# A change to a kernel

A Trainium2 kernel in raw Bass. Each change is traced through the code before it is run; then its result is given, and at the end why.

## The inputs

The reference program's inputs, by name, type and shape:

~~~text
x: float32 [1250, 512]
src: int32 [41250]
dst: int32 [41250]
edge_attr_512: float32 [41250, 512]
L0_gnn_virt_h: float32 [1, 512]
L0_gnn_virt_edge_index: int32 [2, 1]
L0_gnn_Wq: float32 [512, 512]
L0_gnn_Wk: float32 [512, 512]
L0_gnn_Wv: float32 [512, 512]
L0_gnn_bn_gamma: float32 [512]
L0_gnn_bn_beta: float32 [512]
L0_mix_w_qkv: float32 [512, 1536]
L0_mix_w_out: float32 [512, 512]
L0_mix_b_out: float32 [512]
L0_ffn_gate_w: float32 [8, 512]
L0_ffn_w1: float32 [8, 512, 128]
L0_ffn_b1: float32 [8, 128]
L0_ffn_w2: float32 [8, 128, 512]
L0_ffn_b2: float32 [8, 512]
L0_ffn_sw1: float32 [512, 512]
L0_ffn_sb1: float32 [512]
L0_ffn_sw2: float32 [512, 512]
L0_ffn_sb2: float32 [512]
L1_gnn_Wm: float32 [512, 512]
L1_gnn_bm: float32 [512]
L1_gnn_Wu: float32 [512, 1024]
L1_gnn_bu: float32 [512]
L1_gnn_gamma: float32 [512]
L1_gnn_beta: float32 [512]
L1_mix_qkv_w: float32 [1536, 512]
L1_mix_qkv_b: float32 [1536]
L1_mix_out_w: float32 [512, 512]
L1_mix_out_b: float32 [512]
L1_mix_ln_gamma: float32 [512]
L1_mix_ln_beta: float32 [512]
L1_ffn_attn_w: float32 [512, 1]
L1_ffn_attn_b: float32 [1]
L1_ffn_gate_w: float32 [512, 8]
L1_ffn_gate_b: float32 [8]
L1_ffn_w1: float32 [8, 512, 256]
L1_ffn_b1: float32 [8, 256]
L1_ffn_w2: float32 [8, 256, 512]
L1_ffn_b2: float32 [8, 512]
~~~

## The kernel

This version passes the check below. Parts that the changes do not touch are left out, as marked.

~~~python
import concourse.bass as bass
from concourse import mybir
from contextlib import ExitStack
import numpy as np
F32 = mybir.dt.float32
F32R = mybir.dt.float32r
BF16 = mybir.dt.bfloat16
FP16 = mybir.dt.float16
I32 = mybir.dt.int32
U32 = mybir.dt.uint32
U16 = mybir.dt.uint16
ALU = mybir.AluOpType
ACT = mybir.ActivationFunctionType
AX = mybir.AxisListType
ds = bass.ds
N = 1250
D = 512
# ... lines 18 to 20 left out
P = 125
NT = N // P
NP = NT // 2
KT = D // 128
EC = 128
GC = 6
# ... lines 27 to 30 left out
EPS = 1e-5
class Kernel:
    def __init__(self, nc, ctx):
        self.nc, self.ctx = nc, ctx
        self.banks = ctx.enter_context(nc.psum_tensor("banks", [128, 8, 512], F32))
        self.sems = []
    def sem(self, name):
        self.sems.append(self.nc.alloc_semaphore(name=name))
        return self.sems[-1]
    def clear(self):
        self.nc.clear_and_free_semaphores(self.sems)
        self.nc.all_engine_barrier()
# ... lines 43 to 49 stand in the diff
        def sb(name, shape, dt):
            return ctx.enter_context(nc.sbuf_tensor(name, shape, dt))
        SW = 418
        idx_i = sb("idx_i", [128, 2, G * GC], I32)
# ... lines 54 to 71 left out
        ct = sb("ct", [128, 3 * SW], F32)
# ... lines 73 to 78 left out
        s_hi = [k.sem(f"s_hi{c}") for c in range(GC)]
        s_lo = [k.sem(f"s_lo{c}") for c in range(GC)]
        s_oh = [k.sem(f"s_oh{c}") for c in range(GC)]
        s_use = [k.sem(f"s_use{c}") for c in range(GC)]
# ... lines 83 to 88 stand in the diff
        block = ctx.enter_context(nc.Block())
        edge_h = edge_attr.rearrange("(c p) f -> c p f", p=EC)
        def visits(eng, t):
            v0 = eng.value_load(tab[0:1, 0, ds(t, 1)], min_val=0, max_val=NT * G)
            v1 = eng.value_load(tab[0:1, 1, ds(t, 1)], min_val=1, max_val=NT * G)
            return v0, v1
        @block.sync
        def _(sp):
            sp.dma_start(idx_i[:, 0, :], src).then_inc(s_idx, 16)
            sp.dma_start(idx_i[:, 1, :], dst).then_inc(s_idx, 16)
            sp.wait_ge(s_tab, 1)
            with sp.Fori(0, NT) as t:
                v0, v1 = visits(sp, t)
                shift = sp.value_load(tab[0:1, 2, ds(t, 1)], min_val=0, max_val=2 * NT * G)
# ... lines 103 to 109 left out
        def _(pool):
# ... lines 111 to 129 left out
            with pool.Fori(0, NT) as t:
                v0, v1 = visits(pool, t)
                with pool.Fori(v0, v1) as v:
                    for c in POOL_LO:
                        pool.wait_ge(s_hi[c], v + 1)
                        pool.wait_ge(s_use[c], v + 1)
                        pool.tensor_tensor(e_lo[:, c, :], raw[:, c, :], e_hi[:, c, :].bitcast(F32),
# ... lines 137 to 142 stand in the diff
            with act.Fori(0, NT) as t:
                v0, v1 = visits(act, t)
                with act.Fori(v0, v1) as v:
                    for c in range(GC):
                        act.wait_ge(s_raw[c], v * 16 + 16)
                        act.wait_ge(s_use[c], v + 1)
# ... lines 149 to 154 stand in the diff
                               banks[:P, 4:6, 0:4 * P])
                act.copy(counts[:, ds(t, 1), 8:NT, :].rearrange("p t a f -> p (t a f)"),
                               banks[:P, 6, 0:2 * P]).then_inc(s_tre, 1)
        @block.vector
        def _(dve):
# ... lines 160 to 164 left out
            dg = dst_f[:, :].rearrange("p (g c) -> p g c", c=GC)
            dve.tensor_reduce(gext[:, 0, :], dg, AX.X, ALU.max).then_inc(s_prep, 1)
            dve.tensor_reduce(gext[:, 1, :], dg, AX.X, ALU.min, negate=True).then_inc(s_prep, 1)
            dve.wait_ge(s_all, 1)
            dve.wait_ge(s_iota, 1)
            step = [5]
            def link(ins):
                step[0] += 1
                ins.then_inc(s_prep, 1)
                dve.wait_ge(s_prep, step[0])
# ... lines 175 to 200 left out
            with dve.Fori(0, NT) as t:
                v0, v1 = visits(dve, t)
                shift = dve.value_load(tab[0:1, 2, ds(t, 1)], min_val=0, max_val=2 * NT * G)
                with dve.Fori(v0, v1) as v:
                    g = dve.snap(nc.s_assert_within(v + shift - NT * G, 0, G - 1))
                    for c in range(GC):
                        chunk = ds(g * GC + c, 1)
                        dve.wait_ge(s_use[c], v + 1)
                        dve.tensor_scalar(oh_s[:, c, :], iota_s[:, :], src_f[:, chunk], None, ALU.is_equal)
                        tile_nodes = iota_t[:, ds(t, 1), :].rearrange("p a f -> p (a f)")
                        dve.tensor_scalar(oh_d[:, c, :], tile_nodes, dst_f[:, chunk], None, ALU.is_equal)
                        dve.tensor_scalar(oh_db[:, c, :], tile_nodes, dst_f[:, chunk], None,
                                          ALU.is_equal).then_inc(s_oh[c], 1)
                        if c not in POOL_LO:
                            dve.wait_ge(s_hi[c], v + 1)
# ... lines 216 to 221 stand in the diff
            for c in range(GC):
                pe.sem_inc(s_use[c], 1)
            pe.sem_inc(s_tr, 1)
            pe.wait_ge(s_tab, 1)
            with pe.Fori(0, NT) as t:
                v0, v1 = visits(pe, t)
                pe.wait_ge(s_ct, t + 1)
# ... lines 229 to 232 left out
                with pe.Fori(v0, v1) as v:
# ... lines 234 to 245 left out
                pe.matmul(banks[:P, 3, :], zero_b[:, 0:P], zero_b[:, :], start=False, stop=True).then_inc(s_fin, 1)
                pe.wait_ge(s_ct, t + 2)
# ... lines 248 to 252 left out
class Weights:
    def __init__(self, k, sb, name, pieces, stages=2):
        self.pieces, self.stages = [], stages
# ... lines 256 to 259 left out
        self.stage = sb(f"{name}_stage", [128, stages, STAGE], F32)
        self.s_in = [k.sem(f"s_{name}_w_in{b}") for b in range(stages)]
        self.s_hi = k.sem(f"s_{name}_w_hi")
        self.s_lo = k.sem(f"s_{name}_w_lo")
    def view(self, n):
        hi = self.pieces[n][1]
        rows, size = hi.shape[0], hi.free_size()
        flat = self.stage[:rows, n % self.stages, 0:size]
        return flat if len(hi.shape) == 2 else flat.rearrange("p (a b) -> p a b", b=hi.shape[-1])
    def load(self, sp, *chosen):
        for n, ((dram, r, rows), _, _) in enumerate(self.pieces):
            if n >= self.stages:
                sp.wait_ge(self.s_lo, n - self.stages + 1)
            if callable(dram):
                dram = dram(*chosen)
            if rows:
                dram = dram[:, r:r + rows]
            sp.dma_start(self.view(n), dram).then_inc(self.s_in[n % self.stages], 16)
    def high(self, act):
        for n, (_, hi, _) in enumerate(self.pieces):
            act.wait_ge(self.s_in[n % self.stages], 16 * (n // self.stages + 1))
            act.copy(hi, self.view(n)).then_inc(self.s_hi, 1)
    def low(self, dve):
        for n, (_, hi, lo) in enumerate(self.pieces):
            dve.wait_ge(self.s_hi, n + 1)
            dve.tensor_tensor(lo, self.view(n), hi.bitcast(F32), ALU.subtract).then_inc(self.s_lo, 1)
    def split(self, pool):
        for n, (_, hi, lo) in enumerate(self.pieces):
            pool.wait_ge(self.s_in[n % self.stages], 16 * (n // self.stages + 1))
            pool.tensor_copy(hi, self.view(n)).then_inc(self.s_hi, 1)
            pool.wait_ge(self.s_hi, n + 1)
            pool.tensor_tensor(lo, self.view(n), hi.bitcast(F32), ALU.subtract).then_inc(self.s_lo, 1)
    def wait(self, pe, pieces=None):
        pe.wait_ge(self.s_lo, pieces or len(self.pieces))
def product(pe, out, lhs, rhs, at, terms, first=True, last=True):
# ... lines 295 to 301 left out
class Normed:
    def __init__(self, k, sb, name, x, mean, rstd, ident, bank, affine=None):
        self.k, self.x, self.mean, self.rstd, self.ident, self.bank = k, x, mean, rstd, ident, bank
# ... lines 305 to 316 left out
    def rows(self, dve, i):
        pair = i % NP if isinstance(i, int) else dve.snap(self.k.nc.s_assert_within(i % NP, 0, NP - 1))
        for h in range(2):
# ... lines 320 to 323 left out
            if self.affine:
                gamma, beta = self.affine
# ... lines 326 to 331 left out
    def transposes(self, pe, i):
        for h in range(2):
            pe.wait_ge(self.s_xn, 2 * i + h + 1)
            for c in range(KT):
                ins = pe.transpose(self.k.banks[:, self.bank + h, c * P:(c + 1) * P],
                                   self.xn[:, h, c * 128:(c + 1) * 128], self.ident[:P, :P])
            ins.then_inc(self.s_xt, 1)
# ... lines 339 to 345 left out
    def low(self, dve, i):
        for h in range(2):
            dve.wait_ge(self.s_xt, 2 * i + h + 1)
            dve.wait_ge(self.s_hi, 2 * i + h + 1)
            dve.tensor_tensor(self.lo[:, :, h, :], self.psum(h), self.hi[:, :, h, :].bitcast(F32),
                              ALU.subtract).then_inc(self.s_lo, 1)
    def wait(self, pe, i):
        pe.wait_ge(self.s_lo, 2 * i + 2)
# ... lines 354 to 357 left out
def chain(eng, sem, start=0):
    n = [start]
    def link(ins):
        n[0] += 1
        ins.then_inc(sem, 1)
        eng.wait_ge(sem, n[0])
    return link
def statistics(k, name, x, mean, rstd, again=None):
    nc = k.nc
    with ExitStack() as ctx:
        stats = ctx.enter_context(nc.sbuf_tensor(f"{name}_stats", [P, NT, nc.vector.BN_STATS_DIM], F32))
        mv = ctx.enter_context(nc.sbuf_tensor(f"{name}_mv", [P, NT, 2], F32))
        var = ctx.enter_context(nc.sbuf_tensor(f"{name}_var", [P, 2, NT], F32))
        s_bn = k.sem(f"s_{name}_bn")
        s_ag = k.sem(f"s_{name}_ag")
        s_st = k.sem(f"s_{name}_st")
        s_sq = k.sem(f"s_{name}_sq")
        block = ctx.enter_context(nc.Block())
# ... lines 376 to 397 left out
        def _(act):
            act.wait_ge(s_st, 2)
            act.activation(var[:, 1, :], var[:, 0, :], ACT.Sqrt).then_inc(s_sq, 1)
            if again is not None:
                act.wait_ge(s_st, 6)
                act.activation(var[:, 1, :], var[:, 0, :], ACT.Sqrt).then_inc(s_sq, 1)
def attention_phase(k, x, y, mean, rstd, counts, ident, Wq, Wk, Wv):
    nc = k.nc
    banks = k.banks
    with ExitStack() as ctx:
        def sb(name, shape, dt):
            return ctx.enter_context(nc.sbuf_tensor(name, shape, dt))
# ... lines 410 to 412 left out
        with ExitStack() as inner:
            def sbi(name, shape, dt):
                return inner.enter_context(nc.sbuf_tensor(name, shape, dt))
# ... lines 416 to 419 left out
            late = Weights(k, sbi, "aq", [(Wq.rearrange("(c p) f -> p c f", p=128), wq[0][:], wq[1][:])])
# ... lines 421 to 432 left out
            def _(sp):
                w.load(sp)
                late.load(sp)
            @block.gpsimd
            def _(pool):
                pool.memset(vs[:, :, :, DH:DH + 1], 1.0).then_inc(s_one, 1)
                late.split(pool)
# ... lines 440 to 502 left out
        on = sb("on", [P, 2, D // 2], F32)
        xt = Normed(k, sb, "att", x, mean, rstd, ident, 0)
# ... lines 505 to 517 left out
        block = ctx.enter_context(nc.Block())
        rows = ((0, 64), (64, 128))
# ... lines 520 to 683 left out
    nc, banks = k.nc, k.banks
    with ExitStack() as ctx:
        def sb(name, shape, dt):
            return ctx.enter_context(nc.sbuf_tensor(name, shape, dt))
        row = sb("bn_row", [P, 2, D], F32)
        sq = sb("bn_sq", [P, 2, D], F32)
        inv = sb("bn_inv", [P, 3, D], F32)
        s_row = k.sem("s_bnr")
# ... lines 692 to 694 left out
        s_u = k.sem("s_bnu")
# ... lines 696 to 699 left out
        block = ctx.enter_context(nc.Block())
# ... lines 701 to 703 left out
        def _(sp):
            sp.dma_start(row[:, 0, :], gamma.partition_broadcast(P)).then_inc(s_row, 16)
            sp.dma_start(row[:, 1, :], beta.partition_broadcast(P)).then_inc(s_row, 16)
# ... lines 707 to 717 left out
        def _(act):
            with act.Fori(0, NP) as i:
                for h in range(2):
                    act.wait_ge(s_d, 2 * i + h + 1)
                    act.wait_ge(s_u, 2 * i + h + 1)
                    act.activation(sq[:, h, :], tile(y, 2 * i + h), ACT.Square).then_inc(s_s, 1)
            act.wait_ge(s_c, 1)
            act.activation(inv[:, 1, :], inv[:, 0, :], ACT.Sqrt).then_inc(s_v, 1)
# ... lines 726 to 745 left out
        def _(pool):
            with pool.Fori(0, NP) as i:
                for h in range(2):
                    pool.wait_ge(s_o, 4 * i + 3 + h)
                    pool.tensor_tensor(tile(y, 2 * i + h), tile(y, 2 * i + h), tile(x, 2 * i + h),
                                       ALU.add).then_inc(s_p, 1)
def mix_phase(k, name, x, y, mean, rstd, ident, mask, head_cols, head_rows, wqkv, qkv_b, q_cols, wout, out_b, affine=None, base=None):
    nc, banks = k.nc, k.banks
    with ExitStack() as ctx:
        def sb(nm, shape, dt):
            return ctx.enter_context(nc.sbuf_tensor(f"{name}_{nm}", shape, dt))
        def sem(nm):
            return k.sem(f"s_{name}_{nm}")
# ... lines 759 to 763 left out
        rows = sb("rows", [P, 5, D], F32)
        s_row = sem("row")
        gb = (rows[:, 3, :], rows[:, 4, :]) if affine else None
        bias = qkv_b is not None
        with ExitStack() as inner:
            def sbi(nm, shape, dt):
                return inner.enter_context(nc.sbuf_tensor(nm, shape, dt))
# ... lines 771 to 814 left out
            def _(pool):
                pool.memset(ones[:, :], 1.0).then_inc(s_one, 1)
                late.split(pool)
# ... lines 818 to 853 left out
            def _(act):
                w.high(act)
                xt.high(act, 0)
                with act.Fori(0, NP) as i:
                    for h in range(2):
# ... lines 859 to 861 left out
                        else:
                            act.wait_ge(s_kp, 2 * i + h + 1)
                            src = banks[:P, 2 + h, :]
# ... lines 865 to 942 left out
        xt = Normed(k, sb, f"{name}q", x, mean, rstd, ident, 0, gb)
# ... lines 944 to 950 left out
        block = ctx.enter_context(nc.Block())
# ... lines 952 to 1066 left out
        def _(pool):
            pool.sem_inc(s_y, 2)
            with pool.Fori(0, NP) as i:
                for h in range(2):
                    t = 2 * i + h
                    if once is not None:
                        pool.wait_ge(s_b, t + 1)
                    pool.wait_ge(s_t, t + 3)
                    pool.tensor_tensor(tile(y, t), tile(y, t), tmp[:, h, :], ALU.add).then_inc(s_y, 1)
def eps_of(name):
    return {"mix0": 1e-6, "mix1": 1e-8}[name]
def flat(a, t):
    return a[:, ds(t, 1), :].rearrange("p a f -> p (a f)")
def plain(a, b, c):
    return a[:, c, :], b[:, c, :]
def experts_phase(k, x, mean, rstd, ident, sel, gate_w, w1, sw1, w2, sw2, b1_cols, b2_rows):
    nc, banks = k.nc, k.banks
    EX, FT = 8, 12
    with ExitStack() as ctx:
        def sb(nm, shape, dt):
            return ctx.enter_context(nc.sbuf_tensor(f"moe_{nm}", shape, dt))
        def sem(nm):
            return k.sem(f"s_moe_{nm}")
# ... lines 1090 to 1101 left out
        late = Weights(k, sb, "moel", [
            (w2.rearrange("e p f -> p e f"), v2[0][:, 0:EX], v2[1][:, 0:EX]),
            (sw2.rearrange("(c p) f -> p c f", p=128), v2[0][:, EX:], v2[1][:, EX:])])
        xt = Normed(k, sb, "moex", x, mean, rstd, ident, 0)
# ... lines 1106 to 1117 left out
        s_ge = sem("ge")
        s_ct = sem("ct")
# ... lines 1120 to 1127 left out
        block = ctx.enter_context(nc.Block())
        LINKS = 22
        order = list(range(EX, FT)) + list(range(EX))
        @block.sync
        def _(sp):
            sp.dma_start(b1[:, :], b1_cols).then_inc(s_bl, 16)
            sp.dma_start(hp[0:EX, :, :].rearrange("p a b -> p (a b)"), sel[:, 0:4 * P]).then_inc(s_bl, 16)
            sp.dma_start(hr[0:EX, :, :].rearrange("p a b -> p (a b)"), sel[:, 4 * P:8 * P]).then_inc(s_bl, 16)
            sp.dma_start(g1[0:EX, 0:2, :, :].rearrange("p a b c -> p (a b c)")[:, 0:EX * 128 - 8 * P],
                         sel[:, 8 * P:EX * 128]).then_inc(s_bl, 16)
            w.load(sp)
            late.load(sp)
        @block.gpsimd
        def _(pool):
            pool.iota(iota8[:, :], [[1, EX]], base=0, channel_multiplier=0,
                      allow_small_or_imprecise_dtypes=True).then_inc(s_c0, 1)
            late.split(pool)
# ... lines 1145 to 1213 left out
        def _(dve):
# ... lines 1215 to 1228 left out
            with dve.Fori(0, NP) as i:
                xt.rows(dve, i + 1)
                n = [0]
                def link(ins):
                    n[0] += 1
                    ins.then_inc(s_gs, 1)
                    dve.wait_ge(s_gs, LINKS * i + n[0])
# ... lines 1236 to 1242 left out
                dve.wait_ge(s_ge, i + 1)
# ... lines 1244 to 1261 left out
                dve.wait_ge(s_ct, i + 1)
# ... lines 1263 to 1266 left out
                dve.tensor_tensor(ctl[0:EX, :, :], tr, cth[0:EX, :, :].bitcast(F32), ALU.subtract).then_inc(s_cc, 1)
                for q in range(FT + 1):
# ... lines 1269 to 1273 left out
                    if q:
                        m, f = q - 1, order[q - 1]
                        dve.wait_ge(s_hh, FT * i + m + 1)
                        dve.tensor_tensor(ht[1][:, f, :, :].rearrange("p h n -> p (h n)"),
                                          (hp if f < EX else hr)[:, m % 2, :],
                                          ht[0][:, f, :, :].bitcast(F32).rearrange("p h n -> p (h n)"),
                                          ALU.subtract).then_inc(s_hl, 1)
                xt.low(dve, i + 1)
                for h in range(2):
# ... lines 1283 to 1289 stand in the diff
            return ctx.enter_context(nc.sbuf_tensor(f"gn_{nm}", shape, dt))
        def sem(nm):
            return k.sem(f"s_gn_{nm}")
        wms = [sb(f"wm{a}", [128, KT, D], F32R) for a in range(2)]
# ... lines 1294 to 1361 stand in the diff
                    product(pe, out, wms, at, feature_tile(f), range(KT), last=False)
                    g = gt[:, :, :].rearrange("p h n -> p (h n)")
# ... lines 1364 to 1412 stand in the diff
                        dve.wait_ge(s_x1, t - 1)
                    dve.tensor_scalar(xf[:, t % 2, :], x[:, t, :], mean[:, t:t + 1], rstd[:, t:t + 1], ALU.subtract,
                                      ALU.mult).then_inc(s_xf, 1)
                if 1 <= t <= NT:
                    dve.wait_ge(s_xh, t)
# ... lines 1418 to 1500 stand in the diff
    with ExitStack() as ctx:
        def sb(nm, shape, dt):
            return ctx.enter_context(nc.sbuf_tensor(f"po_{nm}", shape, dt))
        def sem(nm):
            return k.sem(f"s_po_{nm}")
        chosen = sb("chosen", [1, TOP], I32)
        gcol = sb("gcol", [P, TOP], F32)
        ones = sb("ones", [P, 128], F32)
        with ExitStack() as inner:
            def sbi(nm, shape, dt):
                return inner.enter_context(nc.sbuf_tensor(f"po_{nm}", shape, dt))
# ... lines 1512 to 1515 left out
            xa = sbi("xa", [P, NT, D], F32)
# ... lines 1517 to 1526 left out
            s_in, s_c, s_x, s_m, s_w, s_s = sem("in"), sem("c"), sem("x"), sem("m"), sem("w"), sem("s")
            s_all, s_e, s_pl, s_gl, s_ge, s_gb = sem("all"), sem("e"), sem("pl"), sem("gl"), sem("ge"), sem("gb")
            block = inner.enter_context(nc.Block())
            @block.sync
            def _(sp):
                sp.dma_start(aw[:, :], attn_w.partition_broadcast(P)).then_inc(s_in, 16)
                sp.dma_start(ab[:, :], attn_b.partition_broadcast(P)).then_inc(s_in, 16)
                sp.dma_start(gw[:, :, :], gate_w.rearrange("(c p) e -> p c e", p=128)).then_inc(s_in, 16)
                sp.dma_start(gb[:, :], gate_b.partition_broadcast(1)).then_inc(s_in, 16)
            @block.gpsimd
            def _(pool):
                pool.memset(ones[:, :], 1.0)
                pool.iota(iota8[:, :], [[1, EX]], base=0, channel_multiplier=0,
                          allow_small_or_imprecise_dtypes=True).then_inc(s_c, 1)
                pool.wait_ge(s_s, 4)
                pool.partition_all_reduce(glob[:, :], top[:, 0:1], 128, bass.bass_isa.ReduceOp.max).then_inc(s_all, 1)
            @block.vector
            def _(dve):
                dve.wait_ge(s_in, 64)
                for t in range(NT + 2):
# ... lines 1547 to 1549 left out
                    if t >= 2:
                        dve.wait_ge(s_m, t - 1)
                        dve.tensor_reduce(sc[:, 0, t - 2:t - 1], xw[:, t % 2, :], AX.X, ALU.add).then_inc(s_w, 1)
                    if 1 <= t <= NT:
# ... lines 1554 to 1556 left out
                        dve.tensor_tensor(xw[:, (t - 1) % 2, :], xa[:, t - 1, :], aw[:, :], ALU.mult).then_inc(s_m, 1)
# ... lines 1558 to 1596 left out
            def _(act):
                act.wait_ge(s_s, 5)
                act.activation(sc[:, 1, :], sc[:, 0, :], ACT.Exp, bias=top[:P, 1:2]).then_inc(s_e, 1)
                act.wait_ge(s_s, 10)
                act.activation(r1[:, 2], r1[:, 1], ACT.Exp).then_inc(s_ge, 1)
# ... lines 1602 to 1636 left out
        late = Weights(k, sb, "pol", pieces)
        xt = Normed(k, sb, "pox", x, mean, rstd, ident, 0)
# ... lines 1639 to 1648 left out
        block = ctx.enter_context(nc.Block())
        @block.sync
        def _(sp):
            e = [sp.value_load(chosen[0:1, j:j + 1], min_val=0, max_val=EX - 1) for j in range(TOP)]
            for j in range(TOP):
                sp.dma_start(b1[:, j * HT:(j + 1) * HT], b1_cols[ds(e[j], 1)].rearrange("a p f -> (a p) f"))\
                  .then_inc(s_b1, 16)
            w.load(sp, e)
            late.load(sp, e)
        @block.gpsimd
        def _(pool):
            late.split(pool)
# ... lines 1661 to 1686 left out
        def _(act):
# ... lines 1688 to 1691 left out
            with act.Fori(0, NP) as i:
                for f in range(FT):
# ... lines 1694 to 1698 left out
                    act.copy(ht[0][:, f, :, :].rearrange("p h n -> p (h n)"), hf[:, f % 2, :]).then_inc(s_hh, 1)
                xt.high(act, i + 1)
                for n in range(2 * TOP):
                    act.wait_ge(s_o, 2 * TOP * i + n + 1)
                    act.wait_ge(s_y, 2 * TOP * i + n + 1)
                    act.activation(eo[:, n % 2, :], banks[:P, 4 + n % 2, :], ACT.Gelu).then_inc(s_g, 1)
        @block.vector
        def _(dve):
# ... lines 1707 to 1712 left out
            with dve.Fori(0, NP) as i:
                xt.rows(dve, i + 1)
                for f in range(FT):
                    dve.wait_ge(s_hh, FT * i + f + 1)
                    dve.tensor_tensor(ht[1][:, f, :, :].rearrange("p h n -> p (h n)"), hf[:, f % 2, :],
                                      ht[0][:, f, :, :].bitcast(F32).rearrange("p h n -> p (h n)"),
                                      ALU.subtract).then_inc(s_hl, 1)
                xt.low(dve, i + 1)
                for n in range(2 * TOP):
# ... lines 1722 to 1726 left out
                    dve.scalar_tensor_tensor(flat(x, t), eo[:, n % 2, :], gcol[:, j:j + 1], flat(x, t), ALU.mult,
                                             ALU.add).then_inc(s_y, 1)
def graph_transformer(nc, x_in, src, dst, edge_attr, ident_in, mask_in, head_cols, head_rows, sel_in, mean_in,
                      wq, wk, wv, bn_gamma, bn_beta, mix0_wqkv, mix0_wout, mix0_bout,
                      f0_gate, f0_w1, f0_sw1, f0_w2, f0_sw2, f0_b1, f0_b2,
                      gn_wm, gn_wu, gn_bias, gn_gamma, gn_beta,
                      mix1_wqkv, mix1_b, mix1_bq, mix1_wout, mix1_bout, mix1_gamma, mix1_beta,
                      f1_attn_w, f1_attn_b, f1_gate_w, f1_gate_b, f1_w1, f1_b1, f1_w2, f1_b2, out):
    counts_d = nc.dram_tensor("edge_counts", [NT, P, NT, P], U16).ap()
    esum_d = nc.dram_tensor("edge_sums", [NT, P, D], F32).ap()
    with ExitStack() as ctx:
        k = Kernel(nc, ctx)
        ident = k.keep("ident", [128, 128], F32)
        mask = k.keep("mask", [128, 128], F32)
        ones_n = k.keep("ones_n", [128, 128], F32)
# ... lines 1742 to 1747 stand in the diff
        with ExitStack() as outer:
            counts = outer.enter_context(nc.sbuf_tensor("counts", [P, NT, NT, P], U16))
            with ExitStack() as inner:
                esum = inner.enter_context(nc.sbuf_tensor("esum", [P, NT, D], F32))
                with nc.Block() as block:
                    @block.sync
                    def _(sp):
                        sp.dma_start(ident[:, :], ident_in).then_inc(s_const, 16)
# ... lines 1756 to 1762 stand in the diff
                        for t in range(NT):
                            sp.dma_start(counts_d[t], counts[:, t, :, :]).then_inc(s_store, 16)
                            sp.dma_start(esum_d[t], esum[:, t, :]).then_inc(s_store, 16)
                        sp.wait_ge(s_store, 2 * NT * 16)
        with ExitStack() as rows:
            x = rows.enter_context(nc.sbuf_tensor("rows_x", [P, NT, D], F32))
            y = rows.enter_context(nc.sbuf_tensor("rows_y", [P, NT, D], F32))
            with ExitStack() as inner:
                counts = inner.enter_context(nc.sbuf_tensor("counts_back", [P, NT, NT, P], U16))
                with nc.Block() as block:
                    @block.sync
                    def _(sp):
                        for t in range(NT):
                            sp.dma_start(x[:, t, :], x_in[t * P:(t + 1) * P, :]).then_inc(s_x, 16)
                            sp.dma_start(counts[:, t, :, :], counts_d[t]).then_inc(s_x, 16)
                        sp.wait_ge(s_x, 2 * NT * 16)
                statistics(k, "st0", x, mean, rstd)
                attention_phase(k, x, y, mean, rstd, counts, ident, wq, wk, wv)
            batchnorm_phase(k, x, y, ones_n, bn_gamma, bn_beta)
            k.clear()
            mix_phase(k, "mix0", x, y, mean, rstd, ident, mask, head_cols, head_rows, mix0_wqkv, None, None, mix0_wout, mix0_bout)
            x, y = y, x
            statistics(k, "st1", x, mean, rstd)
            experts_phase(k, x, mean, rstd, ident, sel_in, f0_gate, f0_w1, f0_sw1, f0_w2, f0_sw2, f0_b1, f0_b2)
            k.clear()
# ... lines 1788 to 1794 stand in the diff
            with nc.Block() as block:
                @block.sync
                def _(sp):
                    for t in range(NT):
                        sp.dma_start(out[t * P:(t + 1) * P, :], y[:, t, :]).then_inc(s_out, 16)
                    sp.wait_ge(s_out, NT * 16)
# ... lines 1801 to 1850 left out
~~~

## The check

Each version is built for the chip and then run in the instruction-level simulator with its race detector on. The run must end, and the outputs must be finite and agree with the reference within bounds. A version can fail by a data race, a semaphore race, a deadlock, NaN or inf, wrong values, a read of memory that it has not written, or a refusal by the build. The simulator fills memory that was never written with NaN and refuses most reads of bytes that still belong to an earlier tile.

## Change 1, to the kernel above

~~~diff
--- before.py
+++ after.py
@@ -43,7 +43,7 @@
         self.sems = []
     def keep(self, name, shape, dt):
         return self.ctx.enter_context(self.nc.sbuf_tensor(name, shape, dt))
-def edge_phase(k, src, dst, edge_attr, counts, esum, ident):
+def edge_phase(k, src, dst, edge_attr, counts, esum, deg, ident):
     nc = k.nc
     ctx = ExitStack()
     with ctx:
@@ -83,6 +83,7 @@
         s_fin = k.sem("s_fin")
         s_ct = k.sem("s_ct")
         s_es = k.sem("s_es")
+        s_deg = k.sem("s_deg")
         s_tr = k.sem("s_tr")
         s_tre = k.sem("s_tre")
         banks = k.banks
@@ -137,6 +138,7 @@
                                            ALU.subtract).then_inc(s_lo[c], 1)
         @block.scalar
         def _(act):
+            act.sem_inc(s_deg, 1)
             act.sem_inc(s_ct, 1)
             act.sem_inc(s_tre, 1)
             act.wait_ge(s_tab, 1)
@@ -149,6 +151,7 @@
                         act.copy(e_hi[:, c, :], raw[:, c, :]).then_inc(s_hi[c], 1)
                 act.wait_ge(s_fin, t + 1)
                 act.wait_ge(s_tr, t + 1)
+                act.wait_ge(s_deg, t + 1)
                 act.copy(ct[:P, :].rearrange("p (b f) -> p b f", b=3), banks[:P, 0:3, 0:SW]).then_inc(s_ct, 1)
                 act.wait_ge(s_tr, t + 2)
                 act.copy(counts[:, ds(t, 1), 0:8, :].rearrange("p t (b a) f -> p (t b) (a f)", b=2),
@@ -216,6 +219,8 @@
                             dve.tensor_tensor(e_lo[:, c, :], raw[:, c, :], e_hi[:, c, :].bitcast(F32),
                                               ALU.subtract).then_inc(s_lo[c], 1)
                 dve.wait_ge(s_fin, t + 1)
+                dve.wait_ge(s_ct, t + 2)
+                dve.tensor_reduce(deg[:, ds(t, 1)], ct[:P, :], AX.X, ALU.add).then_inc(s_deg, 1)
                 dve.tensor_copy(esum[:, ds(t, 1), :].rearrange("p a f -> p (a f)"), banks[:P, 3, :]).then_inc(s_es, 1)
         @block.tensor
         def _(pe):
@@ -1283,7 +1288,7 @@
                     dve.wait_ge(s_o, 2 * i + h + 2)
                     dve.tensor_tensor(flat(x, 2 * i + h), flat(x, 2 * i + h), banks[:P, 6 + h, :],
                                       ALU.add).then_inc(s_y, 1)
-def graph_phase(k, x, y, mean, rstd, ident, counts_d, esum_d, wm, wu, bias_rows, gamma, beta):
+def graph_phase(k, x, y, mean, rstd, ident, deg, counts_d, esum_d, wm, wu, bias_rows, gamma, beta):
     nc, banks = k.nc, k.banks
     with ExitStack() as ctx:
         def sb(nm, shape, dt):
@@ -1294,68 +1299,102 @@
         wus = [sb(f"wu{a}", [128, 2 * KT, D], F32R) for a in range(2)]
         wbs = [sb(f"wb{a}", [2, 2, D], F32R) for a in range(2)]
         w = Weights(k, sb, "gn", [(wm.rearrange("(c p) f -> p c f", p=128), wms[0][:], wms[1][:]),
-                                  (wu.rearrange("(c p) f -> p c f", p=128), wus[0][:], wus[1][:]),
                                   (bias_rows, wbs[0][:], wbs[1][:])])
+        late = Weights(k, sb, "gnl", [(wu.rearrange("(c p) f -> p c f", p=128), wus[0][:], wus[1][:])], stages=1)
         xa = [sb(f"xa{a}", [P, NT, D], F32R) for a in range(2)]
         xf = sb("xf", [P, 2, D], F32)
-        ones = sb("ones", [P, 2], F32R)
+        row = late.stage[:P, 0, :].rearrange("p (a f) -> p a f", a=2)
         cin = sb("cin", [P, NT, P], U16)
         ein = sb("ein", [P, D], F32)
         cs = [sb(f"cs{a}", [P, NT, P], F32R) for a in range(2)]
-        dg = sb("dg", [P, 4], F32)
-        ag = sb("ag", [P, D + 2], F32)
+        rd = sb("rd", [P, 3, NT], F32)
+        ag = sb("ag", [P, 2, D + 2], F32)
         at = [sb(f"at{a}", [128, KT, 2, P], F32R) for a in range(2)]
         gt = sb("gt", [2, 2, P], F32R)
         mt = [sb(f"mt{a}", [128, KT, 2, P], F32R) for a in range(2)]
         xt = Normed(k, sb, "gnx", x, mean, rstd, ident, 0)
         og = sb("og", [P, 2, D], F32)
+        stats = sb("stats", [P, NT, nc.vector.BN_STATS_DIM], F32)
+        mv = sb("mv", [P, NT, 2], F32)
+        lr = sb("lr", [P, 3, NT], F32)
+        s_row = sem("row")
         s_xf, s_xh, s_x1 = sem("xf"), sem("xh"), sem("x1")
+        s_rd = sem("rd")
         s_in = [sem(f"in{a}") for a in range(2)]
         s_ch, s_cl = sem("ch"), sem("cl")
         s_ag = sem("ag")
-        s_dg = sem("dg")
+        s_e1 = sem("e1")
+        s_e2 = sem("e2")
         s_at = sem("at")
         s_ah, s_al = sem("ah"), sem("al")
-        s_mp, s_mh, s_ml = sem("mp"), sem("mh"), sem("ml")
-        s_u, s_ge, s_gx = sem("u"), sem("ge"), sem("gx")
+        s_mp = sem("mp")
+        s_mh, s_ml = sem("mh"), sem("ml")
+        s_u = sem("u")
+        s_ge = sem("ge")
+        s_gx, s_go = sem("gx"), sem("go")
+        s_bs, s_yb = sem("bs"), sem("yb")
+        s_ln, s_sq, s_f1, s_f2 = sem("ln"), sem("sq"), sem("f1"), sem("f2")
         block = ctx.enter_context(nc.Block())
-        LINKS = 6
+        def tile_of(eng, n):
+            return n % NT if isinstance(n, int) else eng.snap(nc.s_assert_within(n % NT, 0, NT - 1))
         @block.sync
         def _(sp):
+            def load(n):
+                t = tile_of(sp, n)
+                sp.wait_ge(s_cl, n + 1)
+                sp.dma_start(cin[:, :, :], counts_d[ds(t, 1), :, :, :].rearrange("t p a d -> (t p) a d")).then_inc(s_in[0], 16)
+                sp.wait_ge(s_e1, n + 1)
+                sp.dma_start(ein[:, :], esum_d[ds(t, 1), :, :].rearrange("t p f -> (t p) f")).then_inc(s_in[1], 16)
+            load(0)
             w.load(sp)
-            with sp.Fori(0, NT) as t:
-                sp.wait_ge(s_cl, t + 1)
-                sp.dma_start(cin[:, :, :], counts_d[ds(t, 1), :, :, :].rearrange("t p a d -> (t p) a d")).then_inc(s_in[0], 16)
-                sp.wait_ge(s_dg, LINKS * t + 1)
-                sp.dma_start(ein[:, :], esum_d[ds(t, 1), :, :].rearrange("t p f -> (t p) f")).then_inc(s_in[1], 16)
+            late.load(sp)
+            load(1)
+            load(2)
+            late.wait(sp)
+            sp.dma_start(row[:, 0, :], gamma.partition_broadcast(P)).then_inc(s_row, 16)
+            sp.dma_start(row[:, 1, :], beta.partition_broadcast(P)).then_inc(s_row, 16)
+            with sp.Fori(0, NP) as i:
+                load(2 * i + 3)
+                load(2 * i + 4)
+            for landed in s_in:
+                sp.wait_ge(landed, (NT + 3) * 16)
+        @block.gpsimd
+        def _(pool):
+            late.split(pool)
+            pool.wait_ge(s_row, 32)
+            with pool.Fori(0, NT) as t:
+                pool.tensor_tensor(flat(y, t), flat(y, t), row[:, 1, :], ALU.add).then_inc(s_yb, 1)
         @block.tensor
         def _(pe):
+            def sums(n, h):
+                pe.wait_ge(s_cl, n + 2)
+                pe.wait_ge(s_e1, n + 1)
+                for c in range(NT):
+                    for m, (a, b) in enumerate(((0, 0), (0, 1), (1, 0))):
+                        ins = pe.matmul(banks[:P, 2 + h, :], cs[a][:, c, :], xa[b][:, c, :], start=c == 0 and m == 0,
+                                        stop=c == NT - 1 and m == 2)
+                ins.then_inc(s_ag, 1)
             pe.sem_inc(xt.s_used, 1)
             pe.sem_inc(s_ag, 1)
+            pe.sem_inc(s_at, 2)
+            pe.sem_inc(s_mp, 1)
+            pe.sem_inc(s_u, 1)
+            pe.wait_ge(s_x1, NT)
+            for n in range(2):
+                sums(n, n)
             xt.transposes(pe, 0)
-            pe.wait_ge(s_x1, NT + 1)
             w.wait(pe)
             with pe.Fori(0, NP) as i:
-                xt.wait(pe, i)
-                xt.transposes(pe, i + 1)
+                pe.wait_ge(s_ge, 2 * i + 1)
                 for h in range(2):
-                    pe.wait_ge(s_cl, 2 * i + h + 2)
-                    pe.wait_ge(s_dg, LINKS * (2 * i + h) + 1)
-                    for n in range(NT):
-                        for m, (a, b) in enumerate(((0, 0), (0, 1), (1, 0))):
-                            pe.matmul(banks[:P, 2, :], cs[a][:, n, :], xa[b][:, n, :], start=n == 0 and m == 0,
-                                      stop=n == NT - 1 and m == 2)
-                    for n in range(NT):
-                        for a in range(2):
-                            ins = pe.matmul(banks[:P, 3, 0:2], cs[a][:, n, :], ones[:, :], start=n == 0 and a == 0,
-                                            stop=n == NT - 1 and a == 1)
-                    ins.then_inc(s_ag, 1)
-                    pe.wait_ge(s_dg, LINKS * (2 * i + h + 1) + 1)
-                    pe.wait_ge(s_al, 2 * i + h + 1)
+                    pe.wait_ge(s_e2, 2 * i + h + 1)
                     for c in range(KT):
-                        pe.transpose(banks[:, 4, c * P:(c + 1) * P], ag[:, c * 128:(c + 1) * 128], ident[:P, :P])
-                    pe.transpose(banks[0:2, 5, 0:P], ag[:, D:D + 2], ident[:P, :P]).then_inc(s_at, 1)
-                pe.wait_ge(s_al, 2 * i + 3)
+                        pe.transpose(banks[:, 4 + h, c * P:(c + 1) * P], ag[:, h, c * 128:(c + 1) * 128], ident[:P, :P])
+                    if h == 0:
+                        pe.wait_ge(s_ml, i * KT + 2)
+                    pe.transpose(banks[0:2, 6 + h, 0:P], ag[:, h, D:D + 2], ident[:P, :P]).then_inc(s_at, 1)
+                sums(2 * i + 2, 0)
+                pe.wait_ge(s_al, 2 * i + 2)
                 for f in range(KT):
                     pe.wait_ge(s_ml, i * KT + f + 1)
                     out = banks[:, 6 + f % 2, 0:2 * P]
@@ -1364,49 +1403,74 @@
                     for a in range(2):
                         ins = pe.matmul(out, wbs[a][:, 0, f * 128:(f + 1) * 128], g, start=False, stop=a == 1)
                     ins.then_inc(s_mp, 1)
+                sums(2 * i + 3, 1)
+                xt.wait(pe, i)
+                xt.transposes(pe, i + 1)
+                late.wait(pe)
+                pe.wait_ge(s_ml, (i + 1) * KT + 2)
                 for h in range(2):
-                    if h == 0:
-                        pe.wait_ge(s_ml, (i + 1) * KT + 2)
-                    pe.wait_ge(s_ge, 2 * i + h + 1)
-                    out = banks[:P, 5, :]
+                    out = banks[:P, 4 + h, :]
                     product(pe, out, xt.parts(), wus, half_of(h), range(KT), last=False)
                     product(pe, out, mt, wus, lambda a, b, c: (a[:, c, h, :], b[:, KT + c, :]), range(KT), first=False,
                             last=False)
                     for a in range(2):
                         ins = pe.matmul(out, gt[:, h, :], wbs[a][:, 1, :], start=False, stop=a == 1)
                     ins.then_inc(s_u, 1)
-                pe.wait_ge(s_u, 2 * i + 2)
-                pe.wait_ge(s_ge, 2 * i + 3)
+                pe.wait_ge(s_u, 2 * i + 3)
                 pe.sem_inc(xt.s_used, 1)
         @block.scalar
         def _(act):
+            def counts_high(n):
+                act.wait_ge(s_in[0], n * 16 + 16)
+                act.wait_ge(s_ag, n + 1)
+                act.copy(cs[0][:, :, :], cin[:, :, :]).then_inc(s_ch, 1)
             act.sem_inc(s_ge, 1)
             for t in range(NT):
                 act.wait_ge(s_xf, t + 1)
                 act.copy(xa[0][:, t, :], xf[:, t % 2, :]).then_inc(s_xh, 1)
+            counts_high(0)
             w.high(act)
+            for n in (1, 2):
+                counts_high(n)
             xt.high(act, 0)
             with act.Fori(0, NP) as i:
+                act.wait_ge(s_mp, KT * i + 1)
+                act.wait_ge(s_u, 2 * i + 1)
                 for h in range(2):
-                    act.wait_ge(s_in[0], (2 * i + h) * 16 + 16)
-                    act.wait_ge(s_ag, 2 * i + h + 1)
-                    act.copy(cs[0][:, :, :], cin[:, :, :]).then_inc(s_ch, 1)
-                    act.wait_ge(s_at, 2 * i + h + 1)
-                    act.copy(at[0][:, :, h, :], banks[:, 4, 0:KT * P].rearrange("p (c n) -> p c n", n=P))
-                    act.copy(gt[:, h, :], banks[0:2, 5, 0:P]).then_inc(s_ah, 1)
+                    act.wait_ge(s_at, 2 * i + h + 3)
+                    act.copy(at[0][:, :, h, :], banks[:, 4 + h, 0:KT * P].rearrange("p (c n) -> p c n", n=P))
+                    act.copy(gt[:, h, :], banks[0:2, 6 + h, 0:P]).then_inc(s_ah, 1)
+                counts_high(2 * i + 3)
                 for f in range(KT):
-                    act.wait_ge(s_mp, KT * i + f + 1)
+                    act.wait_ge(s_mp, KT * i + f + 2)
                     act.copy(mt[0][:, f, :, :].rearrange("p h n -> p (h n)"), banks[:, 6 + f % 2, 0:2 * P]).then_inc(s_mh, 1)
+                counts_high(2 * i + 4)
                 for h in range(2):
-                    act.wait_ge(s_u, 2 * i + h + 1)
-                    act.activation(og[:, h, :], banks[:P, 5, :], ACT.Gelu).then_inc(s_ge, 1)
+                    act.wait_ge(s_u, 2 * i + h + 2)
+                    act.wait_ge(s_go, 2 * i + h + 1)
+                    act.activation(og[:, h, :], banks[:P, 4 + h, :], ACT.Gelu).then_inc(s_ge, 1)
                 xt.high(act, i + 1)
+            act.wait_ge(s_ln, 1)
+            act.activation(lr[:, 1, :], lr[:, 0, :], ACT.Sqrt).then_inc(s_sq, 1)
         @block.vector
         def _(dve):
+            def counts_low(n):
+                dve.wait_ge(s_ch, n + 1)
+                dve.tensor_tensor(cs[1][:, :, :], cin[:, :, :], cs[0][:, :, :].bitcast(F32),
+                                  ALU.subtract).then_inc(s_cl, 1)
+            def average(n, h):
+                t = tile_of(dve, n)
+                dve.wait_ge(s_in[1], n * 16 + 16)
+                dve.wait_ge(s_ag, n + 2)
+                dve.wait_ge(s_at, n + 1)
+                dve.tensor_tensor(ag[:, h, 0:D], banks[:P, 2 + h, :], ein[:, :], ALU.add).then_inc(s_e1, 1)
+                dve.tensor_copy(ag[:, h, D:D + 1], rd[:, 2, ds(t, 1)])
+                dve.wait_ge(s_e1, n + 2)
+                dve.tensor_scalar(ag[:, h, 0:D], ag[:, h, 0:D], rd[:, 1, ds(t, 1)], None, ALU.mult).then_inc(s_e2, 1)
             dve.sem_inc(s_cl, 1)
-            dve.sem_inc(s_al, 1)
+            dve.sem_inc(s_e1, 1)
             dve.sem_inc(s_ml, 2)
-            dve.sem_inc(s_dg, 1)
+            dve.sem_inc(s_go, 2)
             for t in range(NT + 1):
                 if t < NT:
                     if t >= 2:
@@ -1418,83 +1482,70 @@
                     dve.wait_ge(s_xf, t)
                     dve.tensor_tensor(xa[1][:, t - 1, :], xf[:, (t - 1) % 2, :], xa[0][:, t - 1, :].bitcast(F32),
                                       ALU.subtract).then_inc(s_x1, 1)
-            dve.memset(ones[:, :].bitcast(F32), 1.0).then_inc(s_x1, 1)
-            dve.wait_ge(s_x1, NT + 1)
-            dve.sem_inc(s_gx, 1)
-            dve.memset(ag[:, D + 1:D + 2], 1.0)
+            counts_low(0)
+            link = chain(dve, s_rd)
+            link(dve.tensor_scalar(rd[:, 0, :], deg[:, :], 1.0, None, ALU.max))
+            link(dve.reciprocal(rd[:, 1, :], rd[:, 0, :]))
+            link(dve.tensor_tensor(rd[:, 2, :], deg[:, :], rd[:, 1, :], ALU.mult))
+            dve.memset(ag[:, :, D + 1:D + 2], 1.0)
+            dve.wait_ge(s_x1, NT)
+            w.low(dve)
+            counts_low(1)
+            average(0, 0)
             xt.rows(dve, 0)
-            w.low(dve)
+            counts_low(2)
+            average(1, 1)
             xt.low(dve, 0)
             with dve.Fori(0, NP) as i:
-                xt.rows(dve, i + 1)
+                for h in range(2):
+                    dve.wait_ge(s_ah, 2 * i + h + 1)
+                    dve.tensor_tensor(at[1][:, :, h, :], banks[:, 4 + h, 0:KT * P].rearrange("p (c n) -> p c n", n=P),
+                                      at[0][:, :, h, :].bitcast(F32), ALU.subtract).then_inc(s_al, 1)
                 for h in range(2):
                     t = 2 * i + h
-                    dve.wait_ge(s_ch, t + 1)
-                    dve.tensor_tensor(cs[1][:, :, :], cin[:, :, :], cs[0][:, :, :].bitcast(F32),
-                                      ALU.subtract).then_inc(s_cl, 1)
-                    n = [1]
-                    def link(ins):
-                        n[0] += 1
-                        ins.then_inc(s_dg, 1)
-                        dve.wait_ge(s_dg, LINKS * t + n[0])
-                    dve.wait_ge(s_ag, t + 2)
-                    dve.wait_ge(s_in[1], t * 16 + 16)
-                    link(dve.tensor_copy(dg[:, 0:2], banks[:P, 3, 0:2]))
-                    link(dve.tensor_scalar(dg[:, 2:3], dg[:, 0:1], 1.0, None, ALU.max))
-                    link(dve.reciprocal(dg[:, 3:4], dg[:, 2:3]))
-                    link(dve.tensor_tensor(ag[:, D:D + 1], dg[:, 0:1], dg[:, 3:4], ALU.mult))
-                    link(dve.tensor_tensor(ag[:, 0:D], banks[:P, 2, :], ein[:, :], ALU.add))
-                    link(dve.tensor_scalar(ag[:, 0:D], ag[:, 0:D], dg[:, 3:4], None, ALU.mult))
-                    assert n[0] == LINKS + 1
-                    dve.wait_ge(s_ah, t + 1)
-                    dve.tensor_tensor(at[1][:, :, h, :], banks[:, 4, 0:KT * P].rearrange("p (c n) -> p c n", n=P),
-                                      at[0][:, :, h, :].bitcast(F32), ALU.subtract).then_inc(s_al, 1)
+                    dve.wait_ge(s_go, t + 1)
+                    dve.tensor_scalar(xf[:, h, :], flat(x, t), mean[:, ds(t, 1)], rstd[:, ds(t, 1)], ALU.subtract,
+                                      ALU.mult).then_inc(s_gx, 1)
+                xt.rows(dve, i + 1)
+                counts_low(2 * i + 3)
+                average(2 * i + 2, 0)
                 for f in range(KT):
                     dve.wait_ge(s_mh, KT * i + f + 1)
                     dve.tensor_tensor(mt[1][:, f, :, :].rearrange("p h n -> p (h n)"), banks[:, 6 + f % 2, 0:2 * P],
                                       mt[0][:, f, :, :].bitcast(F32).rearrange("p h n -> p (h n)"),
                                       ALU.subtract).then_inc(s_ml, 1)
+                counts_low(2 * i + 4)
+                average(2 * i + 3, 1)
                 for h in range(2):
                     t = 2 * i + h
-                    dve.wait_ge(s_gx, 4 * i + 1)
-                    dve.tensor_scalar(xf[:, h, :], flat(x, t), mean[:, ds(t, 1)], rstd[:, ds(t, 1)], ALU.subtract,
-                                      ALU.mult).then_inc(s_gx, 1)
+                    dve.wait_ge(s_gx, t + 1)
+                    dve.wait_ge(s_ge, t + 2)
+                    dve.tensor_tensor(flat(x, t), xf[:, h, :], og[:, h, :], ALU.add).then_inc(s_go, 1)
+                xt.low(dve, i + 1)
                 for h in range(2):
                     t = 2 * i + h
-                    dve.wait_ge(s_gx, 4 * i + 3 + h)
-                    dve.wait_ge(s_ge, t + 2)
-                    dve.tensor_tensor(flat(x, t), xf[:, h, :], og[:, h, :], ALU.add).then_inc(s_gx, 1)
-                xt.low(dve, i + 1)
-    with ExitStack() as ctx:
-        row = ctx.enter_context(nc.sbuf_tensor("gn_row", [P, 2, D], F32))
-        s_row = k.sem("s_gn_row")
-        s_fin = k.sem("s_gn_fin")
-        m2 = ctx.enter_context(nc.sbuf_tensor("gn_m2", [P, NT], F32))
-        r2 = ctx.enter_context(nc.sbuf_tensor("gn_r2", [P, NT], F32))
-        statistics(k, "gn2", x, m2, r2)
-        block = ctx.enter_context(nc.Block())
-        @block.sync
-        def _(sp):
-            sp.dma_start(row[:, 0, :], gamma.partition_broadcast(P)).then_inc(s_row, 16)
-            sp.dma_start(row[:, 1, :], beta.partition_broadcast(P)).then_inc(s_row, 16)
-        @block.vector
-        def _(dve):
+                    dve.wait_ge(s_go, t + 3)
+                    dve.bn_stats(flat(stats, t), flat(x, t)).then_inc(s_bs, 1)
+            dve.wait_ge(s_bs, NT)
+            for t in range(NT):
+                dve.bn_aggr(mv[:, t, :], stats[:, t, :]).then_inc(s_bs, 1)
+            dve.wait_ge(s_bs, 2 * NT)
+            dve.tensor_scalar(lr[:, 0, :], mv[:, :, 1], EPS, None, ALU.add).then_inc(s_ln, 1)
+            dve.wait_ge(s_sq, 1)
+            dve.reciprocal(lr[:, 2, :], lr[:, 1, :]).then_inc(s_ln, 1)
+            dve.wait_ge(s_ln, 2)
             dve.wait_ge(s_row, 32)
+            dve.wait_ge(s_yb, NT)
             with dve.Fori(0, NP) as i:
-                for step in range(4):
-                    for h in range(2):
-                        t = 2 * i + h
-                        if step:
-                            dve.wait_ge(s_fin, 8 * i + 2 * step - 1 + h)
-                        if step == 0:
-                            ins = dve.tensor_scalar(flat(x, t), flat(x, t), m2[:, ds(t, 1)], r2[:, ds(t, 1)],
-                                                    ALU.subtract, ALU.mult)
-                        elif step < 3:
-                            ins = dve.tensor_tensor(flat(x, t), flat(x, t), row[:, step - 1, :],
-                                                    (ALU.mult, ALU.add)[step - 1])
-                        else:
-                            ins = dve.tensor_tensor(flat(y, t), flat(y, t), flat(x, t), ALU.add)
-                        ins.then_inc(s_fin, 1)
+                for h in range(2):
+                    t = 2 * i + h
+                    dve.scalar_tensor_tensor(flat(x, t), flat(x, t), mv[:, ds(t, 1), 0], row[:, 0, :], ALU.subtract,
+                                             ALU.mult).then_inc(s_f1, 1)
+                for h in range(2):
+                    t = 2 * i + h
+                    dve.wait_ge(s_f1, t + 1)
+                    dve.scalar_tensor_tensor(flat(y, t), flat(x, t), lr[:, 2, ds(t, 1)], flat(y, t), ALU.mult,
+                                             ALU.add).then_inc(s_f2, 1)
 def pooled_phase(k, x, mean, rstd, ident, attn_w, attn_b, gate_w, gate_b, w1, b1_cols, w2, b2):
     nc, banks = k.nc, k.banks
     EX, HT, TOP = 8, 2, 2
@@ -1742,6 +1793,7 @@
         mean = k.keep("mean", [P, NT], F32)
         rstd = k.keep("rstd", [P, NT], F32)
         again = k.keep("again", [P, NT], F32)
+        deg = k.keep("deg", [P, NT], F32)
         s_const = k.sem("s_const")
         s_x = k.sem("s_x")
         s_store = k.sem("s_store")
@@ -1756,7 +1808,7 @@
                         sp.dma_start(mask[:, :], mask_in).then_inc(s_const, 16)
                         sp.dma_start(ones_n[:, :], mean_in).then_inc(s_const, 16)
                         sp.wait_ge(s_const, 48)
-                edge_phase(k, src, dst, edge_attr, counts, esum, ident)
+                edge_phase(k, src, dst, edge_attr, counts, esum, deg, ident)
                 with nc.Block() as block:
                     @block.sync
                     def _(sp):
@@ -1788,7 +1840,7 @@
             statistics(k, "st2", x, mean, rstd, again)
             mix_phase(k, "mix1", x, y, mean, again, ident, mask, head_cols, head_rows, mix1_wqkv, mix1_b, mix1_bq, mix1_wout, mix1_bout,
                       affine=(mix1_gamma, mix1_beta), base=(mean, rstd))
-            graph_phase(k, x, y, mean, rstd, ident, counts_d, esum_d, gn_wm, gn_wu, gn_bias, gn_gamma, gn_beta)
+            graph_phase(k, x, y, mean, rstd, ident, deg, counts_d, esum_d, gn_wm, gn_wu, gn_bias, gn_gamma, gn_beta)
             statistics(k, "st3", y, mean, rstd)
             pooled_phase(k, y, mean, rstd, ident, f1_attn_w, f1_attn_b, f1_gate_w, f1_gate_b, f1_w1, f1_b1, f1_w2, f1_b2)
             s_out = k.sem("s_out")
~~~

### Trace

1. Inventory, in diff order.
- `edge_phase` gains `deg` and `s_deg`. ACT seeds `s_deg` and waits on it before writing `ct`; DVE reduces `ct` into `deg`.
- `graph_phase` takes `deg`. `wu` moves to `late` (one stage, split on gpsimd), and `row` aliases `late.stage`.
- `ag` gets two halves. New buffers: `rd`, `stats`, `mv`, `lr`. New semaphores: `s_rd`, `s_e1`, `s_e2`, `s_go`, `s_bs`, `s_yb`, `s_ln`, `s_sq`, `s_f1`, `s_f2`.
- SP: `load(n)` for n = 0..12. Gpsimd: adds beta to `y`.
- PE: `sums` in banks 2/3, `ag` transposes in 4/5 and 6/7, projections in 6/7, outputs in 4/5.
- ACT and DVE: reordered pipelines. Statistics and the final affine move inside this block.
- Top level: `deg` kept and passed.

2. Edge phase. `s_ct` is seeded 1, so the copy of tile t brings it to t+2, which is what DVE awaits before its reduce. `s_deg` is seeded 1 and the reduce of t-1 brings it to t+1, which is what ACT awaits before overwriting `ct` at t. At t=0 it passes on the seed, and at t=9 it needs 10, from reduce 8. Could DVE's new wait close a cycle? ACT's copy at t needs `s_fin`, `s_tr` t+1 and reduce t-1, none of which sits behind reduce t.

3. Does `deg` hold the old degree? `ct[:P, :]` has 3*418 = 1254 columns for 1250 sources, and the old value summed the transposed counts over sources. Both give the row sum by destination node, if columns 1250..1253 are zero. The filling of `iota_s` and of padded edges is left out; the count is by equality with source indices, so nothing printed puts an edge there.

4. Prologue seeds: `s_cl`=1, `s_e1`=1, `s_ag`=1, `s_at`=2, `s_mp`=1, `s_u`=1, `s_ge`=1, `s_go`=2, `s_ml`=2. `load(0)` passes at once. `counts_high(0)` needs `s_in[0]`≥16 and `s_ag`≥1. `counts_low(0)` makes `s_cl`=2, and `sums(0,0)` makes `s_ag`=2. `w.load` needs `w.low`, which follows `counts_low(0)`, so SP goes on. `late.load` depends on gpsimd alone.
`load(1)` cin needs `s_cl`≥2. `counts_high(1)` needs `s_in[0]`≥32 and `s_ag`≥2. `average(0,0)` needs `s_ag`≥2 and `s_at`≥1, and makes `s_e1`=2. That releases `load(1)`'s ein and then `load(2)` cin (`s_cl`≥3). `counts_low(2)` is traced after that average, so it is reachable. `average(1,1)` needs `s_in[1]`≥32, `s_ag`≥3, `s_at`≥2. No cycle.

5. Loop i=0. PE passes `s_ge`≥1 and `s_e2`≥1,2, and transposes raise `s_at` to 3, 4, as ACT expects. `sums(2,0)` needs `s_cl`≥4 and `s_e1`≥3, both from the prologue, so `s_ag`=4. `counts_high(3)` needs `s_ag`≥4 and load 3 (`s_cl`≥4). `average(2,0)` needs `s_ag`≥4, `s_at`≥3, `s_in[1]`≥48. `sums(3,1)` then needs `s_cl`≥5 and `s_e1`≥4; `counts_high(4)` needs `s_ag`≥5 and load 4. DVE reaches `mt` lows only after these, while PE can run projections f=0,1 ahead; no dependency returns to them.

6. Middle i=2: `sums(6)` makes `s_ag`=8, `counts_high(7)` awaits 8, and `average(6)` awaits `s_at`≥7, which tile 4's transpose (4+3) gives. Last i=4: sums 10 and 11, averages 10 and 11 through `n % NT` = 0, 1, and loads 11 and 12. Loads total 13 = NT+3, so SP's final 208 is exact. `counts_high(12)` needs `s_ag`≥13, which `sums(11)` supplies.

7. DMA counts: can two transfers share a level? `load(n+1)` cin waits for `counts_low(n)`, itself behind `s_in[0]` 16(n+1); ein waits for `average(n)`. One transfer per semaphore is in flight, so full increments cannot mix.

8. PSUM reuse.
- Banks 2/3: `sums(n)` awaits `s_e1` n+1, hence average n-1, and by order n-2, the bank's reader.
- Banks 4/5: gelu of both halves brings `s_ge` to 2i+1 before new transposes; outputs come after `s_al` 2i+2, so both ACT and DVE have read.
- Banks 6/7: transposes wait `s_ml` 4i+2, the last low of the preceding trip. Projection f=0 follows `s_al`, which is behind `s_ah` from the `gt` copy.
Every two-engine use of a bank is separated by semaphore waits, as the Trainium skill's PSUM page demands.

9. SBUF reuse. `at`, `gt`, `mt` are rewritten after `s_mp` 4i+1 and `s_u` 2i+1. `og` and `xf` are guarded by `s_go` t+1, add of t-2. The `ag` column copy carries no increment; does `s_e2` cover it? It comes from a later instruction on the same VectorE queue, which the Trainium skill calls strict FIFO. The read-after-write inside `ag[:, h, 0:D]` waits on `s_e1` n+2.

10. `row` over the stage: SP runs `late.wait(sp)` before the DMAs, so gpsimd's last read is over; both readers await 32. Its width fits only if `STAGE` is 1024; that line is left out.

11. Tail. `bn_stats` awaits `s_go` t+3, the add of t. Aggregates await NT, then 2*NT. Sqrt and reciprocal pass by `s_ln` 1, `s_sq` 1, `s_ln` 2. Algebra: (x-m)*gamma, times rstd, plus (y+beta) equals the old sum. `s_yb` ≥ NT orders gpsimd's `y` writes. Operands `mv[:, ds(t, 1), 0]` and `lr[:, 2, ds(t, 1)]` are [P,1]; gpsimd touches SBUF alone.

12. Space per partition with STAGE 1024. Weights 16384+32768+8192 = 57344; stages 12288 gives 69632; `xa` 40960 gives 110592; `xf` 4096, `cin` 2500, `ein` 2048, `cs` 10000 give 129236; `rd` 120, `ag` 4112, `at` 8000, `gt` 1000, `mt` 8000 give 150468; Normed's visible xn/hi/lo 12096, `og` 4096, `stats`+`mv`+`lr` 440 give 167100. `x` and `y` add 81920 if each is 10*512*4 = 20480 times two... each is 20480, so 40960 together: 208060. Kept buffers 1696 give 209756. Likewise `xa` is two of 20480, matching 40960. Against about 212992, some 3.2 KB remain; padding and unseen Normed buffers are the uncertainty.

13. Weighing. No deadlock or unordered access appears. The riskiest new access is the overwrite of `late.stage` by gamma/beta, closed by `late.wait(sp)`. Remaining exposure is the tight space and the unseen `STAGE`. The forecast is a pass.

Verdict before the run: it passes the check (chance of passing: 84 in 100).

### Result

The version passed the check.

## Why change 1 passed

A near version failed with a semaphore race:

~~~text
SemaphoreRace: The program ends on core 0 but no engine of the core is ordered after these semaphore increments. Wait for each on core 0 before the program ends (a plain Pool drain also waits for Pool's own DMAs):
  semaphore $179 s_gn_in1: SP (I-6144) (incremented it to 208)
~~~

From that version to this one:

~~~diff
--- before.py
+++ after.py
@@ -1357,4 +1357,6 @@
                 load(2 * i + 3)
                 load(2 * i + 4)
+            for landed in s_in:
+                sp.wait_ge(landed, (NT + 3) * 16)
         @block.gpsimd
         def _(pool):
~~~

The easiest place to break is the tail of the prefetch. SP issues `load(0)` to `load(12)`: three before its loop and ten in it. Each `ein` transfer adds 16 to `s_in[1]`, which ends at 13 × 16 = 208. DVE's last `average` is n = 2·4+3 = 11, and its `dve.wait_ge(s_in[1], n * 16 + 16)` asks for 192. Nothing consumes the thirteenth `ein` transfer, the one from `load(12)`.

`s_in[0]` differs. `counts_high(2 * i + 4)` runs at n = 12 and ACT waits for 208 there.

The near version lacked only `for landed in s_in:` with `sp.wait_ge(landed, (NT + 3) * 16)`. Its message names exactly the uncovered one: `s_gn_in1`, incremented by SP to 208, with no engine ordered after it. With NT = 10 the added wait is 13 × 16 = 208, so SP stays until that last transfer has landed. The message states the rule: each such increment must be waited for before the program ends.

Within the pipeline, the next `cin` transfer waits on `s_cl` and the next `ein` transfer on `s_e1`. Each semaphore therefore has one transfer in flight.

On a chip. No chip run of this version is shown, and a pass in the simulator leaves that open.

The trace in hindsight. The forecast was right. Step 6 decided it with "Loads total 13 = NT+3, so SP's final 208 is exact". It did not say why the wait is needed: DVE stops at 192 on `s_in[1]`.

Step 5 is false in "DVE reaches `mt` lows only after these", since "these" takes in `sums(3,1)`. At i = 0 PE reaches `sums(3,1)` only after projection f = 3, which needs `s_ml` ≥ 4, the seed 2 plus two `mt` lows. Those lows come first.

Step 12 first says "x and y add 81920". The value is 40960, as it then corrects, and its total of 209756 recounts.

Steps 3, 10 and 12 rested on left-out lines, as did the piece counts behind step 4. The result settles that the kernel fits and that the simulator accepts step 9's order for the `ag` column.

To carry over. When a change makes a loop prefetch ahead of its consumers, compare the last value each DMA semaphore reaches with the highest value any engine waits for, and check that a wait covers the transfers nobody consumes.
